# Causal multi-head attention, then a top-2 mixture of eight experts

A Trainium2 kernel in raw Bass, and a series of changes to it. Each change is traced through the code, then its result is given.

The first block runs attention over B batches of 512 rows, with softmax and normalisation, and keeps the normalised rows in `x1`; routing picks two experts per row and scatters rows into the DRAM buffers `x_slots`, in two chunks. The second block, `experts`, works through each chunk in blocks of 128 slot rows. In `steps`, the step number c runs on from chunk to chunk, and every stage of a block has a fixed offset k: the sync engine loads `x_in`, the tensor engine transposes and multiplies into PSUM banks, the scalar and vector engines empty those banks, and the sync engine stores `y_out` to `y_slots`. Many steps of a chunk run in a hardware loop with `steady` set, where `has` is always true, between peeled steps at both ends. Semaphore counts taken from block numbers order the engines, and GPSIMD and the vector engine combine the stored rows of the first chunk beside the work on the second.

## The inputs

The reference program's inputs, by name, type and shape:

~~~text
L0_attn_x: float32 [16, 512, 128]
L0_attn_Wq: float32 [128, 128]
L0_attn_bq: float32 [128]
L0_attn_Wk: float32 [128, 128]
L0_attn_bk: float32 [128]
L0_attn_Wv: float32 [128, 128]
L0_attn_bv: float32 [128]
L0_attn_Wo: float32 [128, 128]
L0_attn_bo: float32 [128]
L0_ffn_gate_w: float32 [128, 8]
L0_ffn_gate_b: float32 [8]
L0_ffn_w1: float32 [8, 128, 512]
L0_ffn_w3: float32 [8, 128, 512]
L0_ffn_w2: float32 [8, 512, 128]
~~~

## The kernel

This version passes the check below. Parts that the changes do not touch are left out, as marked.

~~~python
from contextlib import ExitStack
import concourse.bass as bass
from concourse import mybir
F32 = mybir.dt.float32
F32R = mybir.dt.float32r
BF16 = mybir.dt.bfloat16
I32 = mybir.dt.int32
ALU = mybir.AluOpType
ACT = mybir.ActivationFunctionType
AX = mybir.AxisListType
P = 128
D = 128
H = 16
HD = D // H
S = 512
NT = S // P
EPS = 1e-5
SCALE = float(HD) ** -0.5
MASKED = -1.0e30
ONES_16 = 1.0 + 0x3F80 / 2**23
PARTS = 3
SPLIT_ROWS = PARTS * PARTS * HD
STACK = SPLIT_ROWS + PARTS
PAIR = 2
LAG = 12
HALF = H // 2
GROUP = 4
NG = H // GROUP
DIAG, LONG, SHORT = S, S, S // 2
HEAD_P = DIAG + LONG + SHORT
E = 8
TOP_K = 2
FF = 512
FC = FF // P
PERIOD = 6
FIRST_STEPS = 8
ROUTING_STEPS = {-1: (0,), 0: (1, 2), 1: (3, 4), 2: (5, 6), 3: (7, 8), 4: (9,), 5: (10,), 6: (11, 12), 7: (13, 14)}
TILES_STEP, RANKS_STEP = 4, 6
CG = 4
ZERO_COLS = 8 * D
SCATTER_SLOT = 4
SCATTERS = (2, 2, 1, 1)
SUM_COL = HD
MISC = [
# ... lines 45 to 48 left out
LATE = 5
class Turn:
    def __init__(self, j, c, B, steady=False):
        self.j, self.c, self.B, self.steady = j, c, B, steady
    def has(self, k):
        return k is not None if self.steady else self.among(self.c, k)
    def among(self, c, k):
        return c == self.B - 3 if k is None else 0 <= c + k < self.B
    def batch(self, k):
        return self.j * 2 + (self.c + (k or 0))
    def parity(self, k):
        return (self.c + k) % 2
    def half(self, k):
        return self.j + (self.c + k) // 2
    def before(self):
        return Turn(self.j, self.c - 1, self.B, self.steady)
    def misc_count(self, name):
        n = 0
        for i in range(-1, self.c + 1):
            for _, other, k in MISC:
                if self.among(i, k):
                    n += 1
                if i == self.c and other == name:
                    return self.j * (2 * sum(k is not None for _, _, k in MISC)) + n
def turns(eng, B, body):
    first = 3
    pairs = (B - 3 - first) // 2
# ... lines 76 to 82 left out
def most_blocks(tiles):
    n, unit = (TOP_K * tiles * P + E * (P - 1)) // P, ZERO_COLS // D
    return -(-n // unit) * unit
class Routing:
    def __init__(self, nc, ctx, a, logits, x1, B):
# ... lines 88 to 94 left out
        def sb(name, shape, dt=F32):
            return ctx.enter_context(nc.sbuf_tensor(name, shape, dt))
        def sem(name):
            return ctx.enter_context(nc.semaphore(name))
        self.x_slots, self.y_slots = (
            [nc.dram_tensor(f"{name}{c}", [n * P, D], F32, kind="Internal").ap() for c, n in enumerate(self.blocks)]
# ... lines 101 to 138 left out
    def zero_slots(self, sp, zeros):
        rows = ZERO_COLS // D * P
        for slots, blocks in zip(self.x_slots, self.blocks):
            for n in range(blocks * P // rows):
                sp.dma_start(slots[n * rows:(n + 1) * rows].rearrange("(p r) d -> p (r d)", p=P), zeros).then_inc(self.zeroed, 16)
    def load_weights(self, sp, arena, part):
        if part == 0:
# ... lines 146 to 148 left out
        else:
            for e in range(E):
                sp.dma_start(arena[:, (2 * E + e) * FF:(2 * E + e + 1) * FF].rearrange("p (c d) -> p c d", c=FC),
                             self.a["w2"][e].rearrange("(c p) d -> p c d", p=P)).then_inc(self.w2_loaded, 16)
    def upper(self, act, arena, probs, n):
        if n == 0:
            act.wait_ge(self.w13_loaded, 16 * 2)
        at = slice(n * FF, (n + 1) * FF)
        act.activation(probs[:, at].bitcast(F32R), arena[:, at], ACT.Copy).then_inc(self.upper_made, 1)
    def lower(self, dve, arena, probs, n):
        dve.wait_ge(self.upper_made, n + 1)
        at = slice(n * FF, (n + 1) * FF)
        self.nc.vector.tensor_tensor(arena[:, at].bitcast(F32R), arena[:, at], probs[:, at], ALU.subtract).then_inc(self.lower_made, 1)
    def constants(self, pool):
        pool.iota(self.iota_i[:], [[-1, E]], base=E, channel_multiplier=0).then_inc(self.iota_made, 1)
        pool.iota(self.block_i[:], [[1, max(self.blocks)]], base=0, channel_multiplier=0).then_inc(self.iota_made, 1)
        pool.memset(self.earlier[:], 1.0).then_inc(self.made, 1)
        pool.memset(self.ones16[:], 1.0).then_inc(self.made, 1)
        pool.memset(self.ones_row[:], 1.0).then_inc(self.made, 1)
        pool.wait_ge(self.made, 3)
        pool.affine_select(out=self.earlier[:], in_=self.earlier[:], compare_op=ALU.is_ge, fill=0.0, base=-1,
                           pattern=[[1, P]], channel_multiplier=-1).then_inc(self.made, 1)
    def scatter(self, pool, c, count=None):
        t0, n = self.chunks[c]
        first = self.sent[c]
# ... lines 174 to 177 left out
        for at in range(first, self.sent[c]):
            tile, k = t0 + at // TOP_K, at % TOP_K
            pool.indirect_dma_start(
                out=self.x_slots[c], out_offset=bass.IndirectOffsetOnAxis(ap=self.slot[k][:, tile:tile + 1], axis=0),
                in_=self.x1[:, tile, :], in_offset=None).then_inc(self.scattered[c], 16)
    def exponentials(self, act, c):
        n = self.chunks[c][1]
        act.wait_ge(self.logits_shifted, c + 1)
        act.activation(self.wide["prob"][:, 0:n, :], self.wide["match"][:, 0:n, :], ACT.Exp).then_inc(self.exp_done, 1)
    def count_tiles(self, pe, c, bank):
        n = self.chunks[c][1]
        pe.wait_ge(self.made, 4)
        pe.wait_ge(self.chosen_made, c + 1)
        return pe.matmul(bank[:, 0:n * E], self.ones16[:], self.chosen[:, 0:n, :].rearrange("p n e -> p (n e)"), start=True, stop=True)
    def count_ranks(self, pe, c, bank):
        n = self.chunks[c][1]
        pe.wait_ge(self.chosen_made, c + 1)
        return pe.matmul(bank[:, 0:n * E], self.earlier[:], self.chosen[:, 0:n, :].rearrange("p n e -> p (n e)"), start=True, stop=True)
    def vector(self, dve, c, stage, bank=None, read=None, value=None):
        v = self.nc.vector
        def link(ins):
            self.links += 1
            ins.then_inc(self.linked, 1)
            dve.wait_ge(self.linked, self.links)
# ... lines 202 to 278 left out
def attention(nc, ctx, a, x1, logits, arena, both_probs, routing, B):
    def sb(name, shape, dt=F32):
        return ctx.enter_context(nc.sbuf_tensor(name, shape, dt))
    def sem(name):
        return ctx.enter_context(nc.semaphore(name))
    stack_cols = H * S
    def stack(parity, which):
        n = stack_cols // 2
        at = (2 * parity + which) * n
        return arena[:, at:at + n].bitcast(BF16).rearrange("p (h t) -> p h t", h=H)
# ... lines 289 to 310 left out
    def probs_of(g, first, count):
        strip = lambda at, width: probs[g % 2][:, GROUP * at + first * width:GROUP * at + (first + count) * width]
        return strip(0, DIAG), strip(DIAG, LONG), strip(DIAG + LONG, SHORT)
# ... lines 314 to 325 left out
    def bank(name):
        return ctx.enter_context(nc.psum_tensor(name, [P, S], F32))
# ... lines 328 to 364 left out
    CONSTS = ((wq, a["wq"]), (qk_bias, a["qk_bias"]), (wk, a["wk"]), (wv, a["wv"]), (wo, a["wo"]),
              (v_bias, a["v_bias"]), (o_bias, a["o_bias"]), (gate_w, a["gate_w"]), (gate_bias, a["gate_bias"]))
    scratch = nc.dram_tensor("parts", [2, 2, PARTS, HD, H, S], BF16, kind="Internal").ap()
    STACK_COPIES = [(q_stack, 0, PARTS * c, 0, PARTS) for c in range(PARTS)]
# ... lines 369 to 373 left out
    def wait_stacks(eng, t, k, half):
        eng.wait_ge(stacked[t.parity(k)][half], 16 * len(STACK_COPIES) * (t.half(k) + 1))
    zeros = probs[1][:, 0:ZERO_COLS]
    ONES_FIRST, ONES = 1, 6
    with nc.Block() as block:
        @block.sync
        def _(sp):
            def body(t):
                if t.has(1):
                    if t.has(-1):
                        sp.wait_ge(m_ready, t.before().misc_count("v"))
                    sp.dma_start(x_t[t.parity(1)][:], a["x_t"][t.batch(1)]).then_inc(x_t_loaded[t.parity(1)], 16)
                if not t.steady and t.c == -1:
                    for tile, src in CONSTS:
                        sp.dma_start(tile[:], src).then_inc(consts_loaded, 16)
                if not t.steady and t.c in (-1, 0):
                    sp.wait_ge(ones_made, ONES_FIRST if t.c == -1 else ONES)
                if not t.steady and t.c == 0:
                    routing.zero_slots(sp, zeros)
                if t.has(1):
                    par = t.parity(1)
                    if t.has(-1):
                        for half in range(2):
                            wait_stacks(sp, t, -1, half)
                            sp.nop(nofuse=True)
                    for n, part_made in enumerate((part1_made, part2_made, part3_made)):
                        sp.wait_ge(part_made, t.batch(1) + 1)
                        for which in range(2):
                            sp.dma_start(scratch[par, which, n].rearrange("d h t -> h d t"),
                                         part[n][:, which, :]).then_inc(parts_written[par], 16)
                    sp.wait_ge(parts_written[par], 16 * 2 * PARTS * (t.half(1) + 1))
                    for half in range(2):
                        if t.has(-1):
                            sp.wait_ge(t_ready[2], (H // PAIR) * t.batch(-1) + (half + 1) * (HALF // PAIR))
                        for stacks, which, row, first, parts in STACK_COPIES:
                            heads = slice(half * HALF, (half + 1) * HALF)
                            sp.dma_start(
                                stacks[par][HD * row:HD * (row + parts), heads, :],
                                scratch[par, which, first:first + parts, :, heads, :].rearrange("n d h t -> (n d) h t"),
                            ).then_inc(stacked[par][half], 16)
                if t.has(-2):
                    sp.wait_ge(normed, NT * (t.batch(-2) + 1))
                    sp.dma_start(x1[:, bass.ds(NT * t.batch(-2), NT), :], x1_now[:]).then_inc(x1_kept, 16)
                if t.has(-1):
                    sp.dma_start(res[:], a["x_rows"][t.batch(-1)]).then_inc(x_rows_loaded, 16)
                if not t.steady and t.c == B:
                    routing.load_weights(sp, arena, 0)
                if not t.steady and t.c == B + 1:
                    sp.wait_ge(t_ready[2], (H // PAIR) * B)
                    routing.load_weights(sp, arena, 1)
# ... lines 424 to 426 left out
        def _(pool):
            routing.constants(pool)
            pool.memset(ident[:], 0.0).then_inc(made, 1)
            pool.memset(ident16[:], 0.0).then_inc(made, 1)
            pool.memset(above[:], 0.0).then_inc(made, 1)
# ... lines 432 to 439 left out
            def mask(t, k, h):
                pool.wait_ge(t_taken[0], H * t.batch(k) + h + 1)
                diagonal, _, _ = probs_of(h // GROUP, h % GROUP - 1, PAIR)
                blocks = diagonal.rearrange("p (b c) -> p b c", c=P)
                pool.nop(nofuse=True)
                pool.affine_select(out=blocks, in_=blocks, compare_op=ALU.is_ge, fill=0.0, base=0,
                                   pattern=[[0, PAIR * NT], [1, P]], channel_multiplier=-1).then_inc(masked, 1)
            def body(t):
                for s in range(H):
                    h, k = ((s - LAG) % H, 0 if s >= LAG else -1)
                    if (t.c, s) == (B - 2, SCATTER_SLOT):
                        pool.wait_ge(x1_kept, 16 * (B - LATE))
                    if (t.c, s) >= (B - 2, SCATTER_SLOT):
                        routing.scatter(pool, 0, SCATTERS[t.c - (B - 2)])
                    if s == 1 and t.has(-2):
                        pool.wait_ge(x_rows_loaded, 16 * (t.batch(-2) + 1))
                        pool.tensor_tensor(res[:], res[:], o_bias[:].rearrange("p (o d) -> p o d", o=1).to_broadcast([P, NT, D]),
                                           ALU.add).then_inc(x_plus_made, 1)
                    if s == 6 and t.has(1):
                        pool.wait_ge(part1_made, t.batch(1) + 1)
                        pool.tensor_tensor(rest[:], qk[:], part[0][:], ALU.subtract).then_inc(rest_made, 1)
                    if s == 8 and t.has(1):
                        pool.wait_ge(part2_made, t.batch(1) + 1)
                        pool.tensor_tensor(part[2][:], rest[:], part[1][:], ALU.subtract).then_inc(part3_made, 1)
                    if s == 9 and t.has(-2):
                        pool.wait_ge(mean_made, NT * (t.batch(-2) + 1))
                        if t.has(-3):
                            pool.wait_ge(normed, NT * (t.batch(-3) + 1))
                        pool.tensor_tensor(var_eps[:], mean_var[:, :, 1], eps_col[:], ALU.add).then_inc(var_eps_made, 1)
                        pool.wait_ge(var_eps_made, t.batch(-2) + 1)
                        pool.tensor_tensor(rstd[:], var_eps[:], minus_half[:], ALU.pow).then_inc(rstd_made, 1)
                    if h % PAIR == 1 and t.has(k):
                        mask(t, k, h)
# ... lines 473 to 477 left out
        def _(pe):
            pe.wait_ge(consts_loaded, 16 * len(CONSTS))
            def scores(t, h):
# ... lines 481 to 484 left out
                q, k = q_stack[par][0:SPLIT_ROWS, h, :], k_stack[par][0:SPLIT_ROWS, h, :]
                def product(bank, at, n, first, blocks):
                    return pe.matmul(bank[:, at:at + blocks * P], q[:, n * P:(n + 1) * P], k[:, first * P:(first + blocks) * P],
                                     start=True, stop=True)
# ... lines 489 to 497 left out
                product(s_bank[1], 0, 3, 0, 3)
                product(s_bank[1], 3 * P, 1, 0, 1).then_inc(s_ready[1], 1)
                if h % PAIR == 0:
                    if not first:
                        pe.wait_ge(s_taken[2], HALF * b + h // PAIR)
                    product(s_bank[2], 0, 2, 0, 2)
                else:
                    product(s_bank[2], SHORT, 2, 0, 2).then_inc(s_ready[2], 1)
            def scores_t(t, kk, h):
                par, b = t.parity(kk), t.batch(kk)
# ... lines 508 to 510 left out
                q, k = q_stack[par][0:STACK, h, :], k_stack[par][0:STACK, h, :]
                def product(bank, at, n, first, blocks):
                    return pe.matmul(bank[:, at:at + blocks * P], k[:, n * P:(n + 1) * P], q[:, first * P:(first + blocks) * P],
                                     start=True, stop=True)
                if not first:
                    pe.wait_ge(t_taken[0], H * b + h)
                for n in range(NT):
                    mm = product(t_bank[0], n * P, n, n, 1)
                mm.then_inc(t_ready[0], 1)
                if not first:
                    pe.wait_ge(t_taken[1], H * b + h)
                product(t_bank[1], 0, 0, 1, 3)
                product(t_bank[1], 3 * P, 2, 3, 1).then_inc(t_ready[1], 1)
                if h % PAIR == 0:
                    if not first:
                        pe.wait_ge(t_taken[2], HALF * b + h // PAIR)
                    product(t_bank[2], 0, 1, 2, 2)
                else:
                    product(t_bank[2], SHORT, 1, 2, 2).then_inc(t_ready[2], 1)
            def context(t, g, piece):
                b = t.batch(-1)
                if piece == 0:
# ... lines 533 to 536 left out
                    if g == 0:
                        pe.wait_ge(m_taken, t.before().misc_count("v"))
                diagonal, long, short = probs_of(g, 0, GROUP)
                runs = [[(long, LONG, 0, 0, 1, 3)],
# ... lines 541 to 548 left out
                if piece == 2:
                    mm.then_inc(c_ready, 1)
            def misc(t, name, k):
                count = t.misc_count(name)
# ... lines 553 to 590 left out
                elif name == "gate":
                    for n in range(NT):
                        mm = pe.matmul(m_bank[:, n * 8:(n + 1) * 8], turned[:, n * P:(n + 1) * P], gate_w[:],
                                       start=True, stop=True)
                mm.then_inc(m_ready, 1)
            def body(t):
                if not t.steady and t.c == 0:
                    pe.wait_ge(made, 8)
                    pe.wait_ge(ones_made, ONES)
                for s in range(H):
                    if t.has(0):
                        scores(t, s)
                    kk = 0 if s >= LAG else -1
                    if t.has(kk):
                        scores_t(t, kk, (s - LAG) % H)
                    if s % GROUP > 0 and t.has(-1):
                        context(t, s // GROUP, s % GROUP - 1)
                    for slot, name, k in MISC:
                        if slot == s and t.has(k):
                            misc(t, name, k)
            turns(pe, B, body)
        @block.scalar
        def _(act):
# ... lines 614 to 628 left out
            def misc(t, name, k):
# ... lines 630 to 637 left out
                elif name in ("max0", "max1"):
                    half = int(name[-1])
                    act.wait_ge(m_ready, count)
                    if t.steady or t.c + k > 0:
                        act.wait_ge(max_stacked[half], 16 * b)
                    act.activation(max_rows[half][:], M16[0:PARTS * HALF, 0:S], ACT.Copy).then_inc(m_taken, 1)
                    act.wait_ge(m_taken, count)
                    act.dma_start(
# ... lines 646 to 648 left out
                elif name == "turn":
                    act.wait_ge(m_ready, count)
                    act.activation(turned[:], m_bank[:], ACT.Copy).then_inc(m_taken, 1)
                elif name == "xturn":
                    act.wait_ge(m_ready, count)
                    act.activation(turned[:], m_bank[:], ACT.Copy).then_inc(m_taken, 1)
            def keep_context(t, k, g):
                act.wait_ge(c_ready, NG * t.batch(k) + g + 1)
                if g == 0 and t.has(-3):
                    act.wait_ge(m_taken, t.before().misc_count("ctx3"))
                act.activation(ctx_t[t.parity(k)][:, g, :], c_bank[:], ACT.Copy).then_inc(c_taken, 1)
            def body(t):
                for s in range(H):
                    if s == 1 and t.has(None):
                        routing.exponentials(act, 0)
                    if not t.steady and t.c == B + 1:
                        if s == 0:
                            act.wait_ge(c_ready, NG * B)
                        routing.upper(act, arena, both_probs, s)
                    if s == 0 and t.has(-2):
                        keep_context(t, -2, NG - 1)
                    if s % GROUP == 0 and s > 0 and t.has(-1):
                        keep_context(t, -1, s // GROUP - 1)
                    for slot, name, k in MISC:
                        if slot == s - 1 and t.has(k):
                            misc(t, name, k)
                    kk = 0 if s >= LAG else -1
                    if t.has(kk):
                        exps(t, kk, (s - LAG) % H)
# ... lines 678 to 680 left out
        def _(dve):
            def ones_below(parity):
                pairs = k_stack[parity][64:P, :, :].rearrange("p h t -> p (h t)").bitcast(F32)
                nc.vector.memset(pairs, ONES_16).then_inc(ones_made, 1)
# ... lines 685 to 705 left out
            def split_maxima(t, half):
# ... lines 707 to 709 left out
                if t.steady or t.c > 0:
                    dve.wait_ge(m_ready, t.before().misc_count("max0") if half == 0 else t.misc_count("max1"))
                dve.wait_ge(s_taken[0], H * b + (half + 1) * HALF)
                dve.wait_ge(max_reduced, H * b + (half + 1) * HALF)
# ... lines 714 to 717 left out
                dve.wait_ge(max_step, step + 1)
                nc.vector.tensor_scalar(pieces[0], m, -1.0, None, ALU.mult).then_inc(max_step, 1)
                dve.wait_ge(max_step, step + 2)
                nc.vector.scalar_tensor_tensor(out=max_rest[:], in0=m, scalar=-1.0, in1=pieces[0], op0=ALU.mult,
# ... lines 722 to 726 left out
            def misc(t, name, k):
# ... lines 728 to 749 left out
                elif name[:3] == "ctx":
                    n = int(name[-1])
                    dve.wait_ge(m_ready, count)
                    if n == 0 and t.has(-3):
                        dve.wait_ge(m_taken, t.before().misc_count("xturn"))
                        dve.wait_ge(x1_kept, 16 * b)
                    strips = m_bank[:].rearrange("p (h c) -> p h c", h=H)
# ... lines 757 to 781 left out
            def normalise(t):
                b = t.batch(-2)
                dve.wait_ge(rstd_made, b + 1)
                dve.wait_ge(m_taken, t.misc_count("turn"))
                for n in range(NT):
                    nc.vector.tensor_scalar(x1_now[:, n, :], res[:, n, :], mean_var[:, n, 0:1], rstd[:, n:n + 1],
                                            ALU.subtract, ALU.mult).then_inc(normed, 1)
            def body(t):
                for s in range(H):
                    if not t.steady and (t.c, s) == (-1, 6):
                        for p in range(2):
                            nc.vector.memset(v_aug[p][:], 1.0).then_inc(ones_made, 1)
                        nc.vector.memset(c_bank[:], 0.0).then_inc(ones_made, 1)
                    if not t.steady and (t.c, s) == (-1, 8):
                        nc.vector.memset(zeros, 0.0).then_inc(ones_made, 1)
                        ones_below(1)
                        dve.wait_ge(ones_made, ONES)
                    for slot, name, k in MISC:
                        if slot == s - 1 and t.has(k):
                            misc(t, name, k)
                    if s == 7 and t.has(1):
                        dve.wait_ge(rest_made, t.batch(1) + 1)
                        nc.vector.tensor_copy(part[1][:], rest[:]).then_inc(part2_made, 1)
                    if s == 10 and t.has(-2):
                        normalise(t)
                    if not t.steady and t.c == B + 1:
                        routing.lower(dve, arena, both_probs, s)
                    if t.has(0):
                        maxima(t, s)
                    if t.has(None) and s < 9:
                        routing.vector(dve, 0, s)
                    if t.has(None) and s == 12:
                        routing.vector(dve, 0, 10)
                    if not t.steady and t.c == B - 2 and s < 3:
                        routing.vector(dve, 0, 12 + s)
            turns(dve, B, body)
class Step:
    def __init__(self, j, c, first, count, period=2, steady=False):
        self.j, self.c, self.first, self.count, self.period, self.steady = j, c, first, count, period, steady
    def has(self, k):
        return self.steady or self.first <= self.c + k < self.first + self.count
    def block(self, k=0):
        return self.j * self.period + (self.c + k)
    def rows(self, k):
        return bass.ds((self.j * self.period + (self.c + k - self.first)) * P, P)
    def parity(self, k=0):
        return (self.c + k) % 2
    def half(self, k=0):
        return self.j * (self.period // 2) + (self.c + k) // 2
    def later(self, k, n):
        return self.steady or self.c + k >= n
def steps(eng, first, count, body, beside=None, turns=None):
    period = PERIOD if beside else 2
    start = first + (4 if first else FIRST_STEPS)
    for c in range(first - 1, start):
        body(Step(0, c, first, count))
    peeled = 2 if beside else 0
    for j in range(peeled):
        for n in range(period):
            body(Step(0, start + j * period + n, first, count))
            beside(j, n)
    if not beside:
        turns = (first + count - 2 - start) // period
    with eng.Fori(peeled, turns) as j:
        for n in range(period):
            body(Step(j, start + n, first, count, period, steady=True))
            if beside:
                beside(j, n)
    for c in range(start + turns * period, first + count + 3):
        body(Step(0, c, first, count))
def experts(nc, ctx, x1, arena, probs, routing, out):
    def sb(name, shape, dt=F32):
        return ctx.enter_context(nc.sbuf_tensor(name, shape, dt))
    def sem(name):
        return ctx.enter_context(nc.semaphore(name))
    tiles, chunks, blocks, first_block, n_blocks = (
        routing.tiles, routing.chunks, routing.blocks, routing.first_block, routing.n_blocks)
    x_slots, y_slots, slot, weight, w_offset = routing.x_slots, routing.y_slots, routing.slot, routing.weight, routing.w_offset
    w1 = [half[:, 0:E * FF].bitcast(F32R) for half in (probs, arena)]
    w3 = [half[:, E * FF:2 * E * FF].bitcast(F32R) for half in (probs, arena)]
    w2 = arena[:, 2 * E * FF:3 * E * FF]
    ident = sb("identity", [P, P])
    x_in = [sb(f"x_in{p}", [P, D]) for p in range(2)]
    x_t = [[sb(f"x_in_t{p}_{half}", [P, P], F32R) for half in ("upper", "lower")] for p in range(2)]
    silu = [sb(f"silu{p}", [P, FF]) for p in range(2)]
    gated = [sb(f"gated{p}", [P, FF]) for p in range(2)]
    h_t = [sb(f"h_t{p}", [P, FC, P]) for p in range(2)]
    y_out = [sb(f"y_out{p}", [P, D]) for p in range(2)]
    picks = [sb(f"picks{p}", [P, CG, TOP_K, D]) for p in range(2)]
    part_sum = sb("part_sum", [P, CG, D])
    total_sum = [sb(f"total_sum{p}", [P, CG, D]) for p in range(2)]
    stats = sb("stats2", [P, CG, 6])
    mean_var = [sb(f"mean_var2{p}", [P, CG, 2]) for p in range(2)]
# ... lines 875 to 879 left out
    def bank(name):
        return ctx.enter_context(nc.psum_tensor(name, [P, S], F32))
# ... lines 882 to 884 left out
    xt_bank = bank("xt_bank")
    y_bank = bank("y_bank")
    made = sem("made2")
    tiles_counted = sem("tiles_counted")
    tiles_read = sem("tiles_read")
    ranks_counted = sem("ranks_counted")
    ranks_read = sem("ranks_read")
    x_loaded = [sem(f"x_loaded{p}") for p in range(2)]
    x_turned = sem("x_turned")
    xt_upper_made = sem("xt_upper_made")
    xt_lower_made = sem("xt_lower_made")
    h1_ready = sem("h1_ready")
    h3_ready = sem("h3_ready")
    silu_made = sem("silu_made")
    h_gated = sem("h_gated")
    ht_ready = sem("ht_ready")
    ht_copied = sem("ht_copied")
    y_ready = sem("y_ready")
    y_copied = sem("y_copied")
    y_stored = [sem(f"y_stored{p}") for p in range(2)]
    gathered = [sem(f"gathered{p}") for p in range(2)]
    summed = sem("summed")
    sum_step = sem("sum_step")
    stats_made = sem("stats_made2")
    mean_made = sem("mean_made2")
    var_eps_made = sem("var_eps_made2")
    rstd_made = sem("rstd_made2")
    final_made = sem("final_made")
    stored = [sem(f"stored{p}") for p in range(2)]
    n_groups = tiles // CG
    beside_turns = min((blocks[1] - 6) // PERIOD, chunks[0][1] // CG // 2)
    assert beside_turns > 1
    def is_number(j, n):
        return isinstance(j, int) and j == n
    def y_all_stored(eng, block):
        for p in range(2):
            eng.wait_ge(y_stored[p], 16 * ((block - p + 1) // 2))
    with nc.Block() as block:
        @block.sync
        def _(sp):
            out_g = out.rearrange("(g n p) d -> g p n d", n=CG, p=P)
            def store(j, p):
                sp.wait_ge(final_made, (j * 2 + (p + 1)) * CG)
                sp.dma_start(out_g[j * 2 + p], final[p][:]).then_inc(stored[p], 16)
            def store_beside(j, n):
                if n == PERIOD // 2 - 1 and not is_number(j, 0):
                    store(j - 1, 1)
                elif n == PERIOD - 1:
                    store(j, 0)
            for c, (_, n_tiles) in enumerate(chunks):
                sp.wait_ge(routing.scattered[c], 16 * TOP_K * n_tiles)
                def load(t, k):
                    sp.dma_start(x_in[t.parity(k)][:], x_slots[c][t.rows(k), :]).then_inc(x_loaded[t.parity(k)], 16)
                def body(t):
                    if t.c == t.first - 1 and not t.steady:
                        load(t, 1)
                        load(t, 2)
                    elif t.has(0) and (t.steady or t.has(2)):
                        sp.wait_ge(x_turned, t.block() + 1)
                        load(t, 2)
                    if t.has(-3):
                        sp.wait_ge(y_copied, t.block(-2))
                        sp.dma_start(y_slots[c][t.rows(-3), :], y_out[t.parity(-3)][:]).then_inc(y_stored[t.parity(-3)], 16)
                steps(sp, first_block[c], blocks[c], body, *((store_beside, beside_turns) if c else ()))
            with sp.Fori(beside_turns, n_groups // 2) as j:
                store(j - 1, 1)
                store(j, 0)
            store(n_groups // 2 - 1, 1)
            y_all_stored(sp, n_blocks)
            for p in range(2):
                sp.wait_ge(stored[p], 16 * (n_groups // 2))
        @block.gpsimd
        def _(pool):
            pool.memset(ident[:], 0.0).then_inc(made, 1)
            pool.memset(eps_col[:], EPS).then_inc(made, 1)
            pool.memset(minus_half[:], -0.5).then_inc(made, 1)
            pool.wait_ge(made, 3)
            pool.affine_select(out=ident[:], in_=ident[:], compare_op=ALU.not_equal, fill=1.0, base=0,
                               pattern=[[-1, P]], channel_multiplier=1).then_inc(made, 1)
            routing.scatter(pool, 1)
            def scale(g):
                p = g % 2
                pool.wait_ge(mean_made, CG * (g + 1))
                if g >= 1:
                    pool.wait_ge(rstd_made, g)
                pool.tensor_tensor(var_eps[:], mean_var[p][:, :, 1], eps_col[:], ALU.add).then_inc(var_eps_made, 1)
                pool.wait_ge(var_eps_made, g + 1)
                if g >= 2:
                    pool.wait_ge(final_made, CG * (g - 1))
                pool.tensor_tensor(rstd[p][:], var_eps[:], minus_half[:], ALU.pow).then_inc(rstd_made, 1)
            for c, (t0, n_tiles) in enumerate(chunks):
                y_all_stored(pool, first_block[c] + blocks[c])
                for g in range(t0 // CG, (t0 + n_tiles) // CG):
# ... lines 978 to 989 left out
        def _(dve):
            v = nc.vector
            def body(t):
                if not t.steady:
                    for stage in ROUTING_STEPS.get(t.c, ()):
                        if stage == 9:
                            dve.wait_ge(tiles_counted, 1)
                            routing.vector(dve, 1, stage, xt_bank, tiles_read, 1)
                        elif stage == 11:
                            dve.wait_ge(ranks_counted, 1)
                            routing.vector(dve, 1, stage, xt_bank, ranks_read, 1)
                        else:
                            routing.vector(dve, 1, stage)
                if t.has(1):
                    dve.wait_ge(xt_upper_made, t.block(2))
                    upper, lower = x_t[t.parity(1)]
                    v.tensor_tensor(lower[:], xt_bank[:, 0:P], upper[:].bitcast(F32), ALU.subtract).then_inc(xt_lower_made, 1)
                if t.has(0):
                    dve.wait_ge(silu_made, t.block(1))
                    dve.wait_ge(h3_ready, t.block(1))
                    if t.later(0, 2):
                        dve.wait_ge(ht_ready, t.block(-1))
                    v.tensor_tensor(gated[t.parity()][:], silu[t.parity()][:], h3_bank[t.parity()][:], ALU.mult).then_inc(h_gated, 1)
            def combine(j, p):
                g = j * 2 + p
# ... lines 1015 to 1031 left out
            def normalise(j, p, former):
                g = j * 2 + p
                dve.wait_ge(rstd_made, g + 1)
                if former:
                    dve.wait_ge(stored[p], 16 * j)
                for n in range(CG):
                    v.tensor_scalar(final[p][:, n, :], total_sum[p][:, n, :], mean_var[p][:, n, 0:1], rstd[p][:, n:n + 1],
                                    ALU.subtract, ALU.mult).then_inc(final_made, 1)
            def combine_beside(j, n):
                if n == 0:
                    combine(j, 0)
                elif n == PERIOD // 2 - 1 and not is_number(j, 0):
                    normalise(j - 1, 1, not is_number(j, 1))
                elif n == PERIOD // 2:
                    combine(j, 1)
                elif n == PERIOD - 1:
                    normalise(j, 0, not is_number(j, 0))
            for c in range(len(chunks)):
                steps(dve, first_block[c], blocks[c], body, *((combine_beside, beside_turns) if c else ()))
            with dve.Fori(beside_turns, n_groups // 2) as j:
                combine(j, 0)
                normalise(j - 1, 1, True)
                combine(j, 1)
                normalise(j, 0, True)
            normalise(n_groups // 2 - 1, 1, True)
        @block.scalar
        def _(act):
            def body(t):
                if t.has(-3):
                    act.wait_ge(y_ready, t.block(-2))
                    if t.later(-3, 2):
                        act.wait_ge(y_stored[t.parity(-3)], 16 * t.half(-3))
                    act.activation(y_out[t.parity(-3)][:], y_bank[:, 0:D], ACT.Copy).then_inc(y_copied, 1)
                if t.has(-2):
                    act.wait_ge(ht_ready, t.block(-1))
                    if t.later(-2, 2):
                        act.wait_ge(y_ready, t.block(-3))
                    act.activation(h_t[t.parity(-2)][:].rearrange("p c t -> p (c t)"), ht_bank[t.parity(-2)][:], ACT.Copy).then_inc(ht_copied, 1)
                if t.has(1):
                    act.wait_ge(x_turned, t.block(2))
                    if t.later(1, 2):
                        act.wait_ge(h3_ready, t.block())
                    act.activation(x_t[t.parity(1)][0][:], xt_bank[:, 0:P], ACT.Copy).then_inc(xt_upper_made, 1)
                if not t.steady and t.c == 0:
                    routing.exponentials(act, 1)
                if t.has(0):
                    act.wait_ge(h1_ready, t.block(1))
                    if t.later(0, 2):
                        act.wait_ge(h_gated, t.block(-1))
                    act.activation(silu[t.parity()][:], h1_bank[t.parity()][:], ACT.Silu).then_inc(silu_made, 1)
            for c in range(len(chunks)):
                steps(act, first_block[c], blocks[c], body)
        @block.tensor
        def _(pe):
            pe.wait_ge(made, 4)
            pe.wait_ge(routing.offsets_made, 1)
            pe.wait_ge(routing.lower_made, 2 * E)
            pe.wait_ge(routing.w2_loaded, 16 * E)
            def offset(t, k):
                return nc.s_assert_within(
                    pe.value_load(w_offset[0:1, bass.ds(t.block(k), 1)]), 0, (E - 1) * FF,
                    skip_runtime_bounds_check_because="VectorE makes it as FF times a count of at most E - 1 comparisons")
            def product(bank, x, w, e):
                pairs = ((0, 0), (0, 1), (1, 0))
                for n, (of_x, of_w) in enumerate(pairs):
                    mm = pe.matmul(bank[:], x[of_x][:], w[of_w][:, bass.ds(e, FF)], start=(n == 0), stop=(n == len(pairs) - 1))
                return mm
            def body(t):
                p = t.parity()
                before = offset(t, -3) if t.has(-3) else None
                e = offset(t, 0) if t.has(0) else None
                if t.has(-3):
                    pe.wait_ge(ht_copied, t.block(-2))
                    for f in range(FC):
                        mm = pe.matmul(y_bank[:, 0:D], h_t[t.parity(-3)][:, f, :], w2[:, bass.ds(before + f * D, D)],
                                       start=(f == 0), stop=(f == FC - 1))
                    mm.then_inc(y_ready, 1)
                if t.has(-2):
                    pe.wait_ge(h_gated, t.block(-1))
                    for f in range(FC):
                        mm = pe.transpose(ht_bank[t.parity(-2)][:, f * P:(f + 1) * P], gated[t.parity(-2)][:, f * P:(f + 1) * P], ident[:])
                    mm.then_inc(ht_ready, 1)
                if t.has(1):
                    if t.later(1, 1):
                        pe.wait_ge(xt_lower_made, t.block(1))
                    if not t.steady and t.c == TILES_STEP:
                        routing.count_tiles(pe, 1, xt_bank).then_inc(tiles_counted, 1)
                        pe.wait_ge(tiles_read, 1)
                    if not t.steady and t.c == RANKS_STEP:
                        routing.count_ranks(pe, 1, xt_bank).then_inc(ranks_counted, 1)
                        pe.wait_ge(ranks_read, 1)
                    pe.wait_ge(x_loaded[t.parity(1)], 16 * (t.half(1) + 1))
                    pe.transpose(xt_bank[:, 0:P], x_in[t.parity(1)][:], ident[:]).then_inc(x_turned, 1)
                if t.has(0):
                    if not t.has(1):
                        pe.wait_ge(xt_lower_made, t.block(1))
                    product(h1_bank[p], x_t[p], w1, e).then_inc(h1_ready, 1)
                    product(h3_bank[p], x_t[p], w3, e).then_inc(h3_ready, 1)
            for c in range(len(chunks)):
                if c:
                    pe.wait_ge(routing.offsets_made, c + 1)
                steps(pe, first_block[c], blocks[c], body)
def build(nc, a, out, B):
    with ExitStack() as ctx:
        x1 = ctx.enter_context(nc.sbuf_tensor("x1", [P, NT * B, D], F32))
        logits = ctx.enter_context(nc.sbuf_tensor("logits", [P, NT * B, E], F32))
        arena = ctx.enter_context(nc.sbuf_tensor("arena", [P, 2 * H * S], F32))
        probs = ctx.enter_context(nc.sbuf_tensor("probs", [P, 2 * GROUP * HEAD_P], F32))
        routing = Routing(nc, ctx, a, logits, x1, B)
        with ExitStack() as own:
            attention(nc, own, a, x1, logits, arena, probs, routing, B)
        with ExitStack() as own:
            experts(nc, own, x1, arena, probs, routing, out)
def kernel(**inputs):
    import concourse.bacc as bacc
    import numpy as np
    from concourse.bass_utils import run_bass_kernel_spmd
    w = {name.split("_", 2)[2]: np.asarray(value) for name, value in inputs.items()}
    B = w["x"].shape[0]
    across = lambda v, n: np.ascontiguousarray(np.broadcast_to(v, (P, n, v.shape[0])))
    layouts = {
        "x_t": w["x"].transpose(0, 2, 1),
        "x_rows": w["x"].reshape(B, NT, P, D).transpose(0, 2, 1, 3),
        "wq": w["Wq"], "wk": w["Wk"], "wv": w["Wv"], "wo": w["Wo"],
# ... lines 1156 to 1162 left out
    a = {name[3:]: nc.dram_tensor(name, v.shape, mybir.dt.from_np(v.dtype), kind="ExternalInput").ap()
         for name, v in layouts.items()}
    out = nc.dram_tensor("out", [B * S, D], F32, kind="ExternalOutput").ap()
# ... lines 1166 to 1169 left out
~~~

## The check

Each version is built for the chip and then run in the instruction-level simulator with its race detector on. The run must end, and the outputs must be finite and agree with the reference within bounds. A version can fail by a data race (a PSUM bank conflict among them), a semaphore race, a deadlock, NaN or inf, wrong values, a read of memory that it has not written, or a refusal by the build. The simulator fills memory that was never written with NaN and refuses most reads of bytes that still belong to an earlier tile.

## Change 1, to the kernel above

~~~diff
--- before.py
+++ after.py
@@ -1088,9 +1088,7 @@
             pe.wait_ge(routing.lower_made, 2 * E)
             pe.wait_ge(routing.w2_loaded, 16 * E)
             def offset(t, k):
-                return nc.s_assert_within(
-                    pe.value_load(w_offset[0:1, bass.ds(t.block(k), 1)]), 0, (E - 1) * FF,
-                    skip_runtime_bounds_check_because="VectorE makes it as FF times a count of at most E - 1 comparisons")
+                return pe.value_load(w_offset[0:1, bass.ds(t.block(k), 1)], min_val=0, max_val=(E - 1) * FF)
             def product(bank, x, w, e):
                 pairs = ((0, 0), (0, 1), (1, 0))
                 for n, (of_x, of_w) in enumerate(pairs):
@@ -1102,12 +1100,16 @@
                 e = offset(t, 0) if t.has(0) else None
                 if t.has(-3):
                     pe.wait_ge(ht_copied, t.block(-2))
+                    if t.later(-3, 1):
+                        pe.wait_ge(y_copied, t.block(-3))
                     for f in range(FC):
                         mm = pe.matmul(y_bank[:, 0:D], h_t[t.parity(-3)][:, f, :], w2[:, bass.ds(before + f * D, D)],
                                        start=(f == 0), stop=(f == FC - 1))
                     mm.then_inc(y_ready, 1)
                 if t.has(-2):
                     pe.wait_ge(h_gated, t.block(-1))
+                    if t.later(-2, 2):
+                        pe.wait_ge(ht_copied, t.block(-3))
                     for f in range(FC):
                         mm = pe.transpose(ht_bank[t.parity(-2)][:, f * P:(f + 1) * P], gated[t.parity(-2)][:, f * P:(f + 1) * P], ident[:])
                     mm.then_inc(ht_ready, 1)
~~~

The change gives the bounds in `offset` to `value_load` in place of `s_assert_within`, and adds tensor-engine waits on `y_copied` and `ht_copied`. Two things are to be checked: whether the scalar engine can reach the awaited counts without later tensor-engine work, and whether `value_load`, given `min_val` and `max_val`, builds and returns an in-range offset for every block.

At step c, `pe.wait_ge(ht_copied, t.block(-2))` asks for c - 2, whose last copy is block c - 3 in ACT's step c - 1. The new `y_copied` count, c - 3, ends with block c - 4, which ACT copies just ahead of it in that same step; for the first block of chunk 1 it is the last copy of chunk 0. ACT's step needs `y_ready` c - 3 and `ht_ready` c - 2 there, both raised in PE's step c - 1. The second new wait asks `ht_copied` for c - 3, less than was already passed. Where `has(-3)` is still false, at the third block step of chunk 1, it asks for a copy that PE awaited in chunk 0. No wait needs later PE work.

The bounds handed to `value_load` are 0 and `(E - 1) * FF` = 3584, the same two that `s_assert_within` held. The removed text gives the value as FF times at most E - 1, so it lies inside. `bass.ds(e, FF)` ends at 4096 = E * FF, and `before + f * D` ends at 3584 + 384 + 128 = 4096. `routing.offsets_made` is awaited before each chunk's reads.

Verdict: it passes the check.

Result: the version passed the check.

## Change 2, on top of change 1

~~~diff
--- before.py
+++ after.py
@@ -1088,7 +1088,9 @@
             pe.wait_ge(routing.lower_made, 2 * E)
             pe.wait_ge(routing.w2_loaded, 16 * E)
             def offset(t, k):
-                return pe.value_load(w_offset[0:1, bass.ds(t.block(k), 1)], min_val=0, max_val=(E - 1) * FF)
+                return nc.s_assert_within(
+                    pe.value_load(w_offset[0:1, bass.ds(t.block(k), 1)]), 0, (E - 1) * FF,
+                    skip_runtime_bounds_check_because="VectorE makes it as FF times a count of at most E - 1 comparisons")
             def product(bank, x, w, e):
                 pairs = ((0, 0), (0, 1), (1, 0))
                 for n, (of_x, of_w) in enumerate(pairs):
@@ -1125,9 +1127,12 @@
                     pe.wait_ge(x_loaded[t.parity(1)], 16 * (t.half(1) + 1))
                     pe.transpose(xt_bank[:, 0:P], x_in[t.parity(1)][:], ident[:]).then_inc(x_turned, 1)
                 if t.has(0):
-                    if not t.has(1):
-                        pe.wait_ge(xt_lower_made, t.block(1))
+                    pe.wait_ge(xt_lower_made, t.block(1))
+                    if t.later(0, 2):
+                        pe.wait_ge(silu_made, t.block(-1))
                     product(h1_bank[p], x_t[p], w1, e).then_inc(h1_ready, 1)
+                    if t.later(0, 2):
+                        pe.wait_ge(h_gated, t.block(-1))
                     product(h3_bank[p], x_t[p], w3, e).then_inc(h3_ready, 1)
             for c in range(len(chunks)):
                 if c:
~~~

The change restores `s_assert_within` in `offset`, makes the `xt_lower_made` wait before the products unconditional, and adds waits on `silu_made` and `h_gated`. Two things are to be checked: whether the counts awaited cover the last readers of `h1_bank[p]` and `h3_bank[p]`, and whether each can be reached without work that the tensor engine issues only after the wait.

At step c, `h1_bank[p]` and `h3_bank[p]` last held block c - 2. ACT's `ACT.Silu` reads the first and raises `silu_made` to c - 1; DVE's multiplication reads the second and raises `h_gated` to c - 1. Both new waits ask for `t.block(-1)`, which is c - 1, and each stands ahead of its `product`. `t.later(0, 2)` exempts blocks 0 and 1 only, whose banks no earlier block has used. The last readers are covered.

Earlier in the same body the `has(-2)` stage runs `pe.wait_ge(h_gated, t.block(-1))`, the same c - 1. DVE raised that count only after `dve.wait_ge(silu_made, t.block(1))`, which at its step c - 2 is also c - 1. Both counts therefore stand before the products begin. With N blocks in chunk 0, steps N and N + 1 of chunk 1 lack `has(-2)`; they ask for N - 1 and N, which PE awaited in chunk 0's tail. Where `has(1)` holds, its stage has just awaited the same `xt_lower_made` count; elsewhere that wait already stood. No new dependency arises.

Verdict: it passes the check.

Result: the version passed the check.

## Change 3, on top of change 2

~~~diff
--- before.py
+++ after.py
@@ -1098,35 +1098,8 @@
                 return mm
             def body(t):
                 p = t.parity()
-                before = offset(t, -3) if t.has(-3) else None
-                e = offset(t, 0) if t.has(0) else None
-                if t.has(-3):
-                    pe.wait_ge(ht_copied, t.block(-2))
-                    if t.later(-3, 1):
-                        pe.wait_ge(y_copied, t.block(-3))
-                    for f in range(FC):
-                        mm = pe.matmul(y_bank[:, 0:D], h_t[t.parity(-3)][:, f, :], w2[:, bass.ds(before + f * D, D)],
-                                       start=(f == 0), stop=(f == FC - 1))
-                    mm.then_inc(y_ready, 1)
-                if t.has(-2):
-                    pe.wait_ge(h_gated, t.block(-1))
-                    if t.later(-2, 2):
-                        pe.wait_ge(ht_copied, t.block(-3))
-                    for f in range(FC):
-                        mm = pe.transpose(ht_bank[t.parity(-2)][:, f * P:(f + 1) * P], gated[t.parity(-2)][:, f * P:(f + 1) * P], ident[:])
-                    mm.then_inc(ht_ready, 1)
-                if t.has(1):
-                    if t.later(1, 1):
-                        pe.wait_ge(xt_lower_made, t.block(1))
-                    if not t.steady and t.c == TILES_STEP:
-                        routing.count_tiles(pe, 1, xt_bank).then_inc(tiles_counted, 1)
-                        pe.wait_ge(tiles_read, 1)
-                    if not t.steady and t.c == RANKS_STEP:
-                        routing.count_ranks(pe, 1, xt_bank).then_inc(ranks_counted, 1)
-                        pe.wait_ge(ranks_read, 1)
-                    pe.wait_ge(x_loaded[t.parity(1)], 16 * (t.half(1) + 1))
-                    pe.transpose(xt_bank[:, 0:P], x_in[t.parity(1)][:], ident[:]).then_inc(x_turned, 1)
                 if t.has(0):
+                    e = offset(t, 0)
                     pe.wait_ge(xt_lower_made, t.block(1))
                     if t.later(0, 2):
                         pe.wait_ge(silu_made, t.block(-1))
@@ -1134,6 +1107,33 @@
                     if t.later(0, 2):
                         pe.wait_ge(h_gated, t.block(-1))
                     product(h3_bank[p], x_t[p], w3, e).then_inc(h3_ready, 1)
+                if not t.steady and t.c == TILES_STEP:
+                    routing.count_tiles(pe, 1, xt_bank).then_inc(tiles_counted, 1)
+                    pe.wait_ge(tiles_read, 1)
+                if not t.steady and t.c == RANKS_STEP:
+                    routing.count_ranks(pe, 1, xt_bank).then_inc(ranks_counted, 1)
+                    pe.wait_ge(ranks_read, 1)
+                if t.has(1):
+                    pe.wait_ge(x_loaded[t.parity(1)], 16 * (t.half(1) + 1))
+                    if t.later(1, 1):
+                        pe.wait_ge(xt_lower_made, t.block(1))
+                    pe.transpose(xt_bank[:, 0:P], x_in[t.parity(1)][:], ident[:]).then_inc(x_turned, 1)
+                if t.has(-1):
+                    pe.wait_ge(h_gated, t.block())
+                    if t.later(-1, 2):
+                        pe.wait_ge(ht_copied, t.block(-2))
+                    for f in range(FC):
+                        mm = pe.transpose(ht_bank[t.parity(-1)][:, f * P:(f + 1) * P], gated[t.parity(-1)][:, f * P:(f + 1) * P], ident[:])
+                    mm.then_inc(ht_ready, 1)
+                if t.has(-2):
+                    e = offset(t, -2)
+                    pe.wait_ge(ht_copied, t.block(-1))
+                    if t.later(-2, 1):
+                        pe.wait_ge(y_copied, t.block(-2))
+                    for f in range(FC):
+                        mm = pe.matmul(y_bank[:, 0:D], h_t[t.parity(-2)][:, f, :], w2[:, bass.ds(e + f * D, D)],
+                                       start=(f == 0), stop=(f == FC - 1))
+                    mm.then_inc(y_ready, 1)
             for c in range(len(chunks)):
                 if c:
                     pe.wait_ge(routing.offsets_made, c + 1)
~~~

The change reorders the tensor engine's `body`, putting the products first and the `gated` transposes and `y_bank` products last, one step earlier than before. Two things are to be checked: whether the waits on `h_gated`, `ht_copied` and `y_copied` form no cycle with the unchanged scalar and vector bodies, and whether `xt_bank` is free when `count_tiles` and `count_ranks` write it.

At step c PE asks `h_gated` for c, `ht_copied` for c - 1 and `y_copied` for c - 2. DVE gives the first in its step c - 1, after `silu_made` c, `h3_ready` c from PE's step c - 1 and `ht_ready` c - 2 from PE's step c - 2. ACT gives the other two at the head of its step c, after `y_ready` c - 2 and `ht_ready` c - 1, both from PE's step c - 1. That head also needs the store of block c - 5, which SP issues once `y_copied` is c - 4. ACT's step c - 1 ends on `x_turned` c + 1 and `h1_ready` c, again PE's step c - 1. DVE's steps 4 and 6 also wait for `tiles_counted` and `ranks_counted`, which PE raises in its own steps 4 and 6. Every edge leads to an earlier PE step, so no cycle forms.

At step 4 `xt_bank` holds block 4. The products ahead of `count_tiles` wait for `xt_lower_made` 5, which DVE raises by its own read of the bank, after ACT's copy raised `xt_upper_made` to 5. Both readers have finished. `pe.wait_ge(tiles_read, 1)` precedes the transpose of block 5. At step 6 the count is 7, and `ranks_read` precedes block 7.

Verdict: it passes the check.

Result: the version passed the check.

## Change 4, on top of change 2

~~~diff
--- before.py
+++ after.py
@@ -832,7 +832,7 @@
         return self.steady or self.c + k >= n
 def steps(eng, first, count, body, beside=None, turns=None):
     period = PERIOD if beside else 2
-    start = first + (4 if first else FIRST_STEPS)
+    start = first + (2 if first else FIRST_STEPS)
     for c in range(first - 1, start):
         body(Step(0, c, first, count))
     peeled = 2 if beside else 0
@@ -912,7 +912,7 @@
     final_made = sem("final_made")
     stored = [sem(f"stored{p}") for p in range(2)]
     n_groups = tiles // CG
-    beside_turns = min((blocks[1] - 6) // PERIOD, chunks[0][1] // CG // 2)
+    beside_turns = min((blocks[1] - 4) // PERIOD, chunks[0][1] // CG // 2)
     assert beside_turns > 1
     def is_number(j, n):
         return isinstance(j, int) and j == n
@@ -1088,9 +1088,7 @@
             pe.wait_ge(routing.lower_made, 2 * E)
             pe.wait_ge(routing.w2_loaded, 16 * E)
             def offset(t, k):
-                return nc.s_assert_within(
-                    pe.value_load(w_offset[0:1, bass.ds(t.block(k), 1)]), 0, (E - 1) * FF,
-                    skip_runtime_bounds_check_because="VectorE makes it as FF times a count of at most E - 1 comparisons")
+                return pe.value_load(w_offset[0:1, bass.ds(t.block(k), 1)], min_val=0, max_val=(E - 1) * FF)
             def product(bank, x, w, e):
                 pairs = ((0, 0), (0, 1), (1, 0))
                 for n, (of_x, of_w) in enumerate(pairs):
~~~

The change starts the later chunk's steady loop at `first + 2`, computes `beside_turns` from `blocks[1] - 4`, and passes the bounds in `offset` to `value_load`. Two things are to be checked: whether every `t.has(k)` in the first steady step names a block of that chunk, and whether the loop ends early enough to keep `load(t, 2)` inside `x_slots`.

With `steady` set, `has` returns True for every k. PE and ACT run chunk 1 without `beside`, so with N blocks in chunk 0 their first steady step is c = N + 2. There `has(-3)` names block N - 1, which belongs to chunk 0 and is already finished.

PE multiplies it into `y_bank` again: its waits ask for `ht_copied` N and `y_copied` N - 1, both reached in chunk 0. ACT's step N + 2 copies `y_bank` again after `y_ready` N, also reached in chunk 0; its `y_stored` wait follows SP's stores. The newest PE work that ACT has waited for is the `h1_bank` product of step N + 1, and after that product PE issues three `h3_bank` matmuls and then the four into `y_bank`. Nothing orders ACT's read against those writes. The Trainium skill's PSUM page says such accesses to one bank and quadrant are not arbitrated and corrupt the read.

SP's loop ends no later than c = N + 2 + (blocks[1] - 4) - 1, so `load(t, 2)` stops at block N + blocks[1] - 1, the last one. That place holds; the first is a race.

Verdict: it fails with a data race.

Result: the version failed with a data race.

~~~text
PsumBankConflict: PSUM bank conflict (core 0): Activation READ(y_bank) and the earlier PE WRITE(y_bank) both use PSUM bank 7, partitions 0-31, and nothing orders them: the earlier instruction is PE instruction #7831 and engine Activation is only synchronized with PE instructions through #7824. Two engines may not access one 2048-byte PSUM bank within the same 32-partition quadrant at the same time, reads included and whether or not their bytes overlap (here partitions 0-127 on PE and 0-127 on Activation): the bank is one single-ported RAM per partition and the hardware does not arbitrate. On trn2 the NEFF runs to completion and NRT reports TRAINIUM_NC_ERROR_TYPE_PSUM_COLLISION (NRT_EXEC_COMPLETED_WITH_ERR, code 1004), a colliding read can return corrupted data and a colliding Activation or DVE write is mostly dropped; measured for every pairing of a PE write, an Activation read or write and a DVE read or write in one block, clean across quadrants and across banks. Order the two with a semaphore wait, or put them on different banks. (neuron-cc's scheduler fences such pairs, in a pass concourse does not run; Tile serializes the accesses to each PSUM bank.)
[cut]
~~~

## Change 5, to the kernel above

~~~diff
--- before.py
+++ after.py
@@ -942,9 +942,9 @@
                     elif t.has(0) and (t.steady or t.has(2)):
                         sp.wait_ge(x_turned, t.block() + 1)
                         load(t, 2)
-                    if t.has(-3):
-                        sp.wait_ge(y_copied, t.block(-2))
-                        sp.dma_start(y_slots[c][t.rows(-3), :], y_out[t.parity(-3)][:]).then_inc(y_stored[t.parity(-3)], 16)
+                    if t.has(-2):
+                        sp.wait_ge(y_copied, t.block(-1))
+                        sp.dma_start(y_slots[c][t.rows(-2), :], y_out[t.parity(-2)][:]).then_inc(y_stored[t.parity(-2)], 16)
                 steps(sp, first_block[c], blocks[c], body, *((store_beside, beside_turns) if c else ()))
             with sp.Fori(beside_turns, n_groups // 2) as j:
                 store(j - 1, 1)
~~~

The change moves the sync engine's store of `y_out` to `y_slots` one step earlier, from `has(-3)` to `has(-2)`. Two things are to be checked: whether the awaited `y_copied` count can be reached without loads or stores that the sync engine issues only afterwards, and whether each store reads its own block before the scalar engine overwrites `y_out`.

At step c SP waits for `t.block(-1)` = c - 1, so block c - 2 must be copied. ACT does this first in its step c + 1, after PE's product, which is first in PE's step c + 1 and waits for ACT's step c. PE's transpose at step c takes block c + 1, loaded by SP at step c - 1; `load(t, 2)` at step c also precedes the store. ACT's copy needs the store of block c - 4, issued at SP's step c - 2. DVE's `dve.wait_ge(stored[p], 16 * j)` asks for a store six steps back. Nothing awaited depends on later SP work.

Let b = c - 2. The store's source `y_out[t.parity(-2)]` and its rows `t.rows(-2)` both name b. ACT rewrites that buffer for block b + 2 only after `16 * t.half(-3)` = 16 * (b // 2 + 1), which counts every store of that parity through b. The next store on that semaphore follows that copy, so one DMA is in flight per semaphore; the Trainium skill's DMA page says the full 16 means all data landed.

Verdict: it passes the check.

Result: the version passed the check.

## Change 6, on top of change 5

~~~diff
--- before.py
+++ after.py
@@ -832,7 +832,7 @@
         return self.steady or self.c + k >= n
 def steps(eng, first, count, body, beside=None, turns=None):
     period = PERIOD if beside else 2
-    start = first + (4 if first else FIRST_STEPS)
+    start = first + (2 if first else FIRST_STEPS)
     for c in range(first - 1, start):
         body(Step(0, c, first, count))
     peeled = 2 if beside else 0
@@ -847,7 +847,7 @@
             body(Step(j, start + n, first, count, period, steady=True))
             if beside:
                 beside(j, n)
-    for c in range(start + turns * period, first + count + 3):
+    for c in range(start + turns * period, first + count + 2):
         body(Step(0, c, first, count))
 def experts(nc, ctx, x1, arena, probs, routing, out):
     def sb(name, shape, dt=F32):
@@ -912,7 +912,7 @@
     final_made = sem("final_made")
     stored = [sem(f"stored{p}") for p in range(2)]
     n_groups = tiles // CG
-    beside_turns = min((blocks[1] - 6) // PERIOD, chunks[0][1] // CG // 2)
+    beside_turns = min((blocks[1] - 4) // PERIOD, chunks[0][1] // CG // 2)
     assert beside_turns > 1
     def is_number(j, n):
         return isinstance(j, int) and j == n
@@ -1079,6 +1079,16 @@
                     if t.later(0, 2):
                         act.wait_ge(h_gated, t.block(-1))
                     act.activation(silu[t.parity()][:], h1_bank[t.parity()][:], ACT.Silu).then_inc(silu_made, 1)
+                if t.has(-1):
+                    act.wait_ge(ht_ready, t.block())
+                    if t.later(-1, 2):
+                        act.wait_ge(y_ready, t.block(-2))
+                    act.activation(h_t[t.parity(-1)][:].rearrange("p c t -> p (c t)"), ht_bank[t.parity(-1)][:], ACT.Copy).then_inc(ht_copied, 1)
+                if t.has(-2):
+                    act.wait_ge(y_ready, t.block(-1))
+                    if t.later(-2, 2):
+                        act.wait_ge(y_stored[t.parity(-2)], 16 * t.half(-2))
+                    act.activation(y_out[t.parity(-2)][:], y_bank[:, 0:D], ACT.Copy).then_inc(y_copied, 1)
             for c in range(len(chunks)):
                 steps(act, first_block[c], blocks[c], body)
         @block.tensor
@@ -1088,9 +1098,7 @@
             pe.wait_ge(routing.lower_made, 2 * E)
             pe.wait_ge(routing.w2_loaded, 16 * E)
             def offset(t, k):
-                return nc.s_assert_within(
-                    pe.value_load(w_offset[0:1, bass.ds(t.block(k), 1)]), 0, (E - 1) * FF,
-                    skip_runtime_bounds_check_because="VectorE makes it as FF times a count of at most E - 1 comparisons")
+                return pe.value_load(w_offset[0:1, bass.ds(t.block(k), 1)], min_val=0, max_val=(E - 1) * FF)
             def product(bank, x, w, e):
                 pairs = ((0, 0), (0, 1), (1, 0))
                 for n, (of_x, of_w) in enumerate(pairs):
@@ -1098,35 +1106,42 @@
                 return mm
             def body(t):
                 p = t.parity()
-                before = offset(t, -3) if t.has(-3) else None
-                e = offset(t, 0) if t.has(0) else None
-                if t.has(-3):
-                    pe.wait_ge(ht_copied, t.block(-2))
+                if t.has(0):
+                    e = offset(t, 0)
+                    pe.wait_ge(xt_lower_made, t.block(1))
+                    if t.later(0, 2):
+                        pe.wait_ge(silu_made, t.block(-1))
+                    product(h1_bank[p], x_t[p], w1, e).then_inc(h1_ready, 1)
+                    if t.later(0, 2):
+                        pe.wait_ge(h_gated, t.block(-1))
+                    product(h3_bank[p], x_t[p], w3, e).then_inc(h3_ready, 1)
+                if not t.steady and t.c == TILES_STEP:
+                    routing.count_tiles(pe, 1, xt_bank).then_inc(tiles_counted, 1)
+                    pe.wait_ge(tiles_read, 1)
+                if not t.steady and t.c == RANKS_STEP:
+                    routing.count_ranks(pe, 1, xt_bank).then_inc(ranks_counted, 1)
+                    pe.wait_ge(ranks_read, 1)
+                if t.has(1):
+                    pe.wait_ge(x_loaded[t.parity(1)], 16 * (t.half(1) + 1))
+                    if t.later(1, 1):
+                        pe.wait_ge(xt_lower_made, t.block(1))
+                    pe.transpose(xt_bank[:, 0:P], x_in[t.parity(1)][:], ident[:]).then_inc(x_turned, 1)
+                if t.has(-1):
+                    pe.wait_ge(h_gated, t.block())
+                    if t.later(-1, 2):
+                        pe.wait_ge(ht_copied, t.block(-2))
                     for f in range(FC):
-                        mm = pe.matmul(y_bank[:, 0:D], h_t[t.parity(-3)][:, f, :], w2[:, bass.ds(before + f * D, D)],
+                        mm = pe.transpose(ht_bank[t.parity(-1)][:, f * P:(f + 1) * P], gated[t.parity(-1)][:, f * P:(f + 1) * P], ident[:])
+                    mm.then_inc(ht_ready, 1)
+                if t.has(-2):
+                    e = offset(t, -2)
+                    pe.wait_ge(ht_copied, t.block(-1))
+                    if t.later(-2, 1):
+                        pe.wait_ge(y_copied, t.block(-2))
+                    for f in range(FC):
+                        mm = pe.matmul(y_bank[:, 0:D], h_t[t.parity(-2)][:, f, :], w2[:, bass.ds(e + f * D, D)],
                                        start=(f == 0), stop=(f == FC - 1))
                     mm.then_inc(y_ready, 1)
-                if t.has(-2):
-                    pe.wait_ge(h_gated, t.block(-1))
-                    for f in range(FC):
-                        mm = pe.transpose(ht_bank[t.parity(-2)][:, f * P:(f + 1) * P], gated[t.parity(-2)][:, f * P:(f + 1) * P], ident[:])
-                    mm.then_inc(ht_ready, 1)
-                if t.has(1):
-                    if t.later(1, 1):
-                        pe.wait_ge(xt_lower_made, t.block(1))
-                    if not t.steady and t.c == TILES_STEP:
-                        routing.count_tiles(pe, 1, xt_bank).then_inc(tiles_counted, 1)
-                        pe.wait_ge(tiles_read, 1)
-                    if not t.steady and t.c == RANKS_STEP:
-                        routing.count_ranks(pe, 1, xt_bank).then_inc(ranks_counted, 1)
-                        pe.wait_ge(ranks_read, 1)
-                    pe.wait_ge(x_loaded[t.parity(1)], 16 * (t.half(1) + 1))
-                    pe.transpose(xt_bank[:, 0:P], x_in[t.parity(1)][:], ident[:]).then_inc(x_turned, 1)
-                if t.has(0):
-                    if not t.has(1):
-                        pe.wait_ge(xt_lower_made, t.block(1))
-                    product(h1_bank[p], x_t[p], w1, e).then_inc(h1_ready, 1)
-                    product(h3_bank[p], x_t[p], w3, e).then_inc(h3_ready, 1)
             for c in range(len(chunks)):
                 if c:
                     pe.wait_ge(routing.offsets_made, c + 1)
~~~

The change moves tensor-engine stages earlier, adds `has(-1)` and `has(-2)` copies to the scalar `body`, shifts the bounds in `steps` and `beside_turns`, and bounds `offset` in `value_load`. Two things are to be checked: whether `ht_copied` and `y_copied` rise exactly once per block, and whether every `t.has(k)` in the first steady step names a block of its own chunk.

ACT's `body` still opens with its `has(-3)` copy of `y_bank` and its `has(-2)` copy of `ht_bank`. The diff appends the same copies for `has(-2)` and `has(-1)`. Block 0 is copied to `h_t[0]` at the end of step 1, after `ht_ready` 1. Step 2 opens with the old copy, which waits for `ht_ready` 1 again and writes `h_t[0]` again. No wait on `ht_copied` separates the two, and the Trainium skill's ScalarE page says back-to-back ACTIVATEs overlap. The two writes race.

This pair writes equal values, so by itself it would leave the right data in `h_t[0]`. The doubled counts would not: PE's product of block 2 asks for `ht_copied` 3 and `y_copied` 2, but block 2's first copy is the fifth increment, so block 0's data can still be in `h_t[0]`.

Chunk 1's first steady step on PE and ACT is c = first + 2; SP and DVE peel two turns before theirs. PE reaches back to `has(-2)`, block first, its own. ACT's old `has(-3)` names first - 1, a block of chunk 0. That second fault comes after all of chunk 0, so the race at step 2 is met first.

Verdict: it fails with a data race.

Result: the version failed with a data race.

~~~text
RaceCondition: Single-core race (core 0)
WRITE(h_t0) without proper synchronization with prior op WRITE(h_t0) which is Activation instruction #856, but this WRITE is only synchronized with Activation instructions through #853.
Prior Instruction I-10541 : ACT Activation wait:S[ht_ready]>=1 out=[dt.float32@h_t0_set:[[512, 128], [1, 512]]] in=[dt.float32@ht_bank0_set:[[512, 128], [1, 512]], 0, 1, 0] func=ActivationFunctionType.Copy  update:S[ht_copied]++1
Current Instruction I-10543 : ACT Activation wait:S[ht_ready]>=1 out=[dt.float32@h_t0_set:[[512, 128], [1, 512]]] in=[dt.float32@ht_bank0_set:[[512, 128], [1, 512]], 0, 1, 0] func=ActivationFunctionType.Copy  update:S[ht_copied]++1
~~~
